# A change to a kernel

A Trainium2 kernel in raw Bass. Each change is traced through the code before it is run; then its result is given, and at the end why.

## The inputs

From the reference program:

~~~python
kernel_name = 'mk_prb_d1_jaxref_r4_513f70'
~~~

The reference program's inputs, by name, type and shape:

~~~text
L0_attn_x: float32 [1, 2048, 512]
L0_attn_slope_rate: float32 [16, 1, 1]
L0_attn_W_qkvu: float32 [2048, 512]
L0_attn_W_out: float32 [512, 512]
L0_ffn_w_router: float32 [512]
L0_ffn_wq: float32 [512, 2048]
L0_ffn_bq: float32 [2048]
L0_ffn_wk: float32 [512, 1024]
L0_ffn_bk: float32 [1024]
L0_ffn_wv: float32 [512, 1024]
L0_ffn_bv: float32 [1024]
L0_ffn_wo: float32 [2048, 512]
L0_ffn_w_gate: float32 [512, 2048]
L0_ffn_w_up: float32 [512, 2048]
L0_ffn_w_down: float32 [2048, 512]
L0_ffn_ln1_w: float32 [512]
L0_ffn_ln2_w: float32 [512]
~~~

## The kernel

This version passes the check below. Parts that the changes do not touch are left out, as marked.

~~~python
import math
import concourse.bass as bass
from concourse import mybir
from contextlib import ExitStack
P = 128
N_TOK, DM = 2048, 512
NH, DH = 16, 32
NK = DM // P
GROUP = 256
G = N_TOK // GROUP
CH = GROUP // P
N_TILES = N_TOK // P
SEL = N_TOK // 8
NS = SEL // P
FH, FKV, FD = 16, 8, 128
NPROJ = 8
PER_SLOT = NPROJ // CH
XT_AHEAD = 4
NX, NXN, NXR = 3, 4, 3
KB = 1024
def build(nc, x, WT, WoT, s_hid, s_head, w_router, wq, bq, wk, bk, wv, bv, wo, w_gate, w_up,
# ... lines 22 to 24 left out
    V, S, T, Q = nc.vector, nc.scalar, nc.tensor, nc.gpsimd
# ... lines 26 to 32 left out
    with ctx:
        start_of_sbuf, end_of_sbuf = nc.sbuf_base + 31 & ~31, nc.sbuf_usable_end
        def at(name, kb, shape, dt=f32):
            offset = start_of_sbuf + int(kb * KB)
            size = math.prod(shape[1:]) * (2 if dt == bf16 else 4)
            assert offset + size <= end_of_sbuf, name
# ... lines 39 to 45 stand in the diff
        KR = at("KR", 64, [P, FKV, SEL])
        x1, delta = (at(n, kb, [P, NS, DM]) for n, kb in (("x1", 64), ("delta", 68)))
        KT, QT, VT, UT = ([at(f"{n}{p}", 80 + 16 * p + 4 * i, [P, CH, DM] if n == "VT" else [P, NK, GROUP]) for p in range(2)]
                          for i, n in enumerate(("KT", "QT", "VT", "UT")))
        raw_w = {q: at(f"raw_{q}", kb, [P, NK, DM]) for q, kb in (("K", 80), ("V", 88), ("Q", 96), ("U", 104))}
        staged = at("staged", 80, [P, 2, 2 * SEL])
        rope1, rope2 = (at(n, kb, [P, 2, SEL]) for n, kb in (("rope1", 88), ("rope2", 90)))
# ... lines 53 to 59 stand in the diff
        one_hot = at("one_hot", 120, [P, N_TILES, SEL], bf16)
        ties = at("ties", 128, [P, N_TOK], bf16)
        XA = at("XA", 132, [P, 2, DM])
        hs = at("hs", 132, [P, NS, DM])
# ... lines 64 to 75 left out
        DEC, A = (at(n, kb, [P, NH, P]) for n, kb in (("DEC", 158), ("A", 166)))
        QD, KD = at("QD", 174, [P, NK, P]), at("KD", 176, [P, DM])
        qdec, sq = (at(n, kb, [P, NK, P]) for n, kb in (("qdec", 178), ("sq", 180)))
        state, state_dec = (at(n, kb, [P, NK, DH]) for n, kb in (("state", 184), ("state_dec", 186)))
        kdec = at("kdec", 182, [P, DM])
        uo = at("uo", 190, [P, 2, NK, P])
# ... lines 82 to 112 left out
        score_all, n_ge, n_gt, n_eq, rank, chosen, place, before = (col(N_TILES) for _ in range(8))
# ... lines 114 to 120 left out
        source = {"K": wide(wk), "V": wide(wv), "Q": wide(wq), "O": tall(wo), "G": wide(w_gate), "U": wide(w_up),
                  "D": tall(w_down)}
        order = ["K0", "V0", "Q0", "V1", "Q1", "K1", "Q2", "O0", "Q3", "O1", "O2", "O3",
                 "G0", "U0", "G1", "U1", "D0", "G2", "U2", "D1", "G3", "U3", "D2", "D3"]
        block_of = {k: n for n, k in enumerate(order)}
        def halves(b):
            return whi[b % 3], wlo[b % 3]
        units = [("K0", 0), ("V0", 0), ("K0", 1), ("V0", 1), ("Q0", 0), ("V1", 0), ("Q0", 1), ("V1", 1)]
        units += [(k, p) for k in ("Q1", "K1", "Q2", "Q3") for p in range(2)]
        in_chunks = 8
        unit_of_step = {0: 8, 1: 9, 2: 10, 3: 11, 4: 12, 5: 13, 7: 14, 8: 15}
# ... lines 132 to 141 stand in the diff
        def unit_needed(h):
            kv = h // (FH // FKV)
            return max(units.index((f"Q{h // 4}", h % 4 // 2)), units.index((f"K{kv // 4}", kv % 4 // 2))) + 1
# ... lines 145 to 152 left out
        def kq_count(u):
            return sum(units[n][0][0] != "V" for n in range(u + 1))
# ... lines 155 to 161 stand in the diff
        def ranked(N, position):
# ... lines 163 to 169 stand in the diff
            return B[6] if M == 1 else turn_bank
        def tiles4(ap):
            return ap.rearrange("p (k m) -> p k m", k=4)
        def chunk(tiles, N):
            return tiles[N // CH % 2][:, :, N % CH * P:(N % CH + 1) * P]
        def sems(names):
            return [ctx.enter_context(nc.semaphore(n)) for n in names.split()]
        class Chain:
            def __init__(self, eng, done):
                self.eng, self.done, self.n = eng, done, 0
            def link(self, ins):
                self.n += 1
# ... lines 182 to 189 stand in the diff
        w_raw = dict(zip("VU", sems("w_raw_v w_raw_u")))
        picked, scattered = sems("picked scattered")
        consts, iota_ok, masks_ok, tok_ok, lag_ok = sems("consts iota_ok masks_ok tok_ok lag_ok")
        decays_ok, dec_ok, causal_ok = sems("decays_ok dec_ok causal_ok")
        k_w_hi, k_w_lo, q_w_hi, q_w_lo, v_w_hi, v_w_lo = sems("k_w_hi k_w_lo q_w_hi q_w_lo v_w_hi v_w_lo")
        u_w_hi, u_w_lo, o_w_hi, o_w_lo = sems("u_w_hi u_w_lo o_w_hi o_w_lo")
        var_ok, rstd_ok, xn_ok, score_ok, gains_ok = sems("var_ok rstd_ok xn_ok score_ok gains_ok")
        xt_ps, xt_hi, xt_lo, proj_ps, proj_sb = sems("xt_ps xt_hi xt_lo proj_ps proj_sb")
        q_dec, kt_ps, k_dec = sems("q_dec kt_ps k_dec")
        s_ps, masked, inter_ps, kv_ps, pv_ps = sems("s_ps masked inter_ps kv_ps pv_ps")
        state_dk, state_ok, uo_ok, sq_ok, sum_sq, rms_ps, ms_ok, r_ok = sems(
            "state_dk state_ok uo_ok sq_ok sum_sq rms_ps ms_ok r_ok")
        uo_hi, uo_lo, out_ps, base_ok, final_ok = sems("uo_hi uo_lo out_ps base_ok final_ok")
        turned_ps, turned_ok, compared, tied, counted = sems("turned_ps turned_ok compared tied counted")
        rank_ok, cnt_ps, oh_ok, idx_ps, idx_ok, pick_read = sems("rank_ok cnt_ps oh_ok idx_ps idx_ok pick_read")
        dve_chain, pool_chain, state_zero = sems("dve_chain pool_chain state_zero")
        fw_hi, fw_lo = sems("fw_hi fw_lo")
        var_s_ok, r_s_ok, hs_ok, ht_ps, tab_ps = sems("var_s_ok r_s_ok hs_ok ht_ps tab_ps")
        cs_ok, ht_hi, ht_lo, sel_ok = sems("cs_ok ht_hi ht_lo sel_ok")
        unit_ps, unit_b, rope_ok, value_ok = sems("unit_ps unit_b rope_ok value_ok")
        sc_ps, sm_ok, exp_ok, pn_ok, pt_ps, pt_ok = sems("sc_ps sm_ok exp_ok pn_ok pt_ps pt_ok")
        sum_ok, ot_ps, ot_hi, ot_lo, wo_ps = sems("sum_ok ot_ps ot_hi ot_lo wo_ps")
        gate_exp, gate_ok = sems("gate_exp gate_ok")
        ao_ok, g_ps, u_ps, sg_ok, mt_ok, mt_hi, mt_lo = sems("ao_ok g_ps u_ps sg_ok mt_ok mt_hi mt_lo")
        down_ps, delta_ok = sems("down_ps delta_ok")
# ... lines 215 to 230 left out
        def _(sp):
# ... lines 232 to 235 left out
            def store_xn(M):
                sp.wait_ge(xn_ok, M + 1)
                sp.dma_start(xn_t[M], XN[M % NXN][:]).then_inc(xn_out[M % NXN], 16)
            def load_xn(M):
                sp.wait_ge(xn_out[M % NXN], 16 * (M // NXN + 1))
                if M >= NXN + 2:
                    sp.wait_ge(xt_ps, M - 1)
                sp.dma_start(XA[:, M % 2, :], xn_t[M]).then_inc(xa_in[M % 2], 16)
            def store_uo(N):
                sp.wait_ge(uo_ok, N + 1)
                sp.dma_start(uo_all[N], uo[:, N % 2].rearrange("p k m -> p (k m)")).then_inc(uo_out[N % 2], 16)
            def load_uo(N):
                if N < 2:
                    sp.wait_ge(ht_ps, 2), sp.wait_ge(sel_ok, NS)
                else:
                    sp.wait_ge(uo_lo, N - 1)
                sp.wait_ge(uo_out[N % 2], 16 * (N // 2 + 1))
                sp.dma_start(UR[:, N % 2].rearrange("p k m -> p (k m)"), uo_all[N]).then_inc(ur_in[N % 2], 16)
            def load_x_again(N):
                if N < 2:
                    sp.wait_ge(tab_ps, 1)
                elif N < NXR:
                    for c in range(2):
                        sp.wait_ge(uo_out[c], 16 * N_TILES // 2)
                else:
                    sp.wait_ge(stored[N % NXR], 16 * (N // NXR))
                sp.dma_start(XR[N % NXR][:], x_t[N]).then_inc(xr_in[N % NXR], 16)
            def store(N):
                sp.wait_ge(final_ok, N + 1)
# ... lines 265 to 275 stand in the diff
            load_x(1)
            for k in range(NK):
                sp.dma_start(raw_w["K"][:, k, :], WT_v[:, k, DM:2 * DM]).then_inc(w_raw_k[k], 16)
            load_x(2)
            for k in range(NK):
                sp.dma_start(raw_w["Q"][:, k, :], WT_v[:, k, 0:DM]).then_inc(w_raw_q[k], 16)
            load_x(3)
            sp.dma_start(raw_w["V"][:], WT_v[:, :, 2 * DM:3 * DM]).then_inc(w_raw["V"], 16)
            sp.dma_start(wr_b[:], w_router.partition_broadcast(P)).then_inc(wr_in, 16)
            sp.dma_start(raw_w["U"][:], WT_v[:, :, 3 * DM:4 * DM]).then_inc(w_raw["U"], 16)
            load_x(4)
            for M in range(NXN):
                store_xn(M)
# ... lines 289 to 299 stand in the diff
                if N == RANK - 1:
                    sp.wait_ge(turned_ok, 1)
                    sp.dma_start(scores_t, score_rows[:]).then_inc(score_out, 16)
                    sp.wait_ge(score_out, 16), sp.wait_ge(xn_ok, N_TILES)
                    for s in range(NXN):
                        sp.wait_ge(xn_out[s], 16 * (N_TILES // NXN))
                    sp.dma_start(s_bc[:], scores.partition_broadcast(P)).then_inc(sbc_in, 16)
                if N == RANK + 2:
                    for dst, src in ((bqkv[:, 0:FKV], bk), (bqkv[:, FKV:FKV + FH], bq), (bqkv[:, FKV + FH:], bv),
                                     (ln12[:, 0, :], ln1), (ln12[:, 1, :], ln2)):
                        sp.dma_start(dst, src).then_inc(part_in, 16)
# ... lines 311 to 342 stand in the diff
                sp.wait_ge(stored[c], 16 * len(range(c, N_TILES, NXR)))
        @block.scalar
        def _(act):
            def first_weights_hi(q, loaded, done, quarters):
                for k in quarters:
                    act.wait_ge(loaded[k], 16)
                    S.activation(W_SPLIT[q][0][:, k, :], raw_w[q][:, k, :], ACT.Copy).then_inc(done, 1)
            def weights_hi(q, high):
                act.wait_ge(w_raw[q], 16)
                for k in range(NK):
                    S.activation(W_SPLIT[q][0][:, k, :], raw_w[q][:, k, :], ACT.Copy).then_inc(high, 1)
            def out_weights_hi():
                act.wait_ge(out_w_in, 16)
                S.activation(Woh[:], raw_out[:], ACT.Copy).then_inc(o_w_hi, 1)
            def xt_high(M):
                act.wait_ge(xt_ps, M + 1)
                act.wait_ge(proj_ps, NPROJ * max(M // CH - 1, 0))
                bank = xt_bank(M)
                S.activation(xTh[:, M // CH % 2, :, M % CH * P:(M % CH + 1) * P], tiles4(bank[:]), ACT.Copy)\
                    .then_inc(xt_hi, 1)
            def evacuate(tile):
# ... lines 364 to 366 left out
                if j == 0:
# ... lines 368 to 374 left out
                    if name == "U":
                        act.wait_ge(v_w_lo, NK), act.wait_ge(u_w_lo, NK), act.wait_ge(uo_ok, used)
# ... lines 377 to 380 left out
                S.activation(dst, B[2 + tile % 2][:], ACT.Silu if name in "KQ" else ACT.Copy).then_inc(proj_sb, 1)
# ... lines 382 to 386 left out
            def mean_square(N):
                act.wait_ge(rms_ps, N + 1)
                S.activation(ms_all[:, N:N + 1], out_bank[:, 0:1], ACT.Identity, bias=eps_rms).then_inc(ms_ok, 1)
            def decay_tables(part):
                act.wait_ge(iota_ok, 3), act.wait_ge(lag_ok, 1), act.wait_ge(shead_in, 16)
                if part == 1:
# ... lines 393 to 395 left out
                    S.activation(bdec, shid, ACT.Exp, scale=-float(P))
                    S.activation(KD[:].rearrange("p (h d) -> p h d", h=NH), shead.unsqueeze(2).to_broadcast([P, NH, DH]),
                                 ACT.Exp, scale=age).then_inc(decays_ok, 1)
                for h in (range(0, 6), range(6, 8), range(8, NH))[part]:
# ... lines 400 to 408 stand in the diff
                    act.wait_ge(ht_ps, NK // 2 * n + k // 2 + 1)
                    if n and k == 0:
                        act.wait_ge(unit_ps, len(units))
                    ins = S.activation(HTh[:, k, :], B[k // 2][:, (k % 2) * SEL:(k % 2 + 1) * SEL], ACT.Copy,
# ... lines 413 to 415 left out
            def unit_values(u):
                act.wait_ge(unit_ps, u + 1)
                S.activation(unit_dst(u), job_bank("unit", u)[:], ACT.Copy).then_inc(value_ok, 1)
            def split_uo(N):
                act.wait_ge(ur_in[N % 2], 16 * (N // 2 + 1))
                if N >= 2:
                    act.wait_ge(uo_lo, N - 1), act.wait_ge(out_ps, N - 1)
                if N == 1:
                    act.wait_ge(state_ok, N_TILES - 1)
                S.activation(uoh[N % 2][:], UR[:, N % 2], ACT.Copy).then_inc(uo_hi, 1)
# ... lines 426 to 442 left out
            for N in slots_of_chunks:
# ... lines 444 to 448 left out
                if N == -2:
                    weights_hi("V", v_w_hi)
# ... lines 451 to 461 stand in the diff
                if N == -2:
                    weights_hi("U", u_w_hi)
# ... lines 464 to 484 stand in the diff
                act.wait_ge(xr_in[N % NXR], 16 * (N // NXR + 1)), act.wait_ge(gains_ok, 1)
                S.activation(XR[N % NXR][:], XR[N % NXR][:], ACT.Identity, scale=gain[:, N:N + 1],
                             bias=shift[:, N:N + 1]).then_inc(base_ok, 1)
            def normalised(h):
# ... lines 489 to 491 left out
                for t, cols in ((0, slice(0, P)), (1, slice(P, 3 * P))):
                    ins = S.activation(PN[:, h % 2, cols], PR[:, h % 2, cols], ACT.Copy, scale=pinv[:, h % 2, t:t + 1])
# ... lines 494 to 501 stand in the diff
                        act.wait_ge(pn_ok, h - 1)
                    for t, cols in ((0, slice(0, P)), (1, slice(P, 3 * P))):
# ... lines 504 to 509 stand in the diff
                        act.wait_ge(ot_ps, p - 1)
# ... lines 511 to 518 stand in the diff
                    act.wait_ge(ot_ps, g + 1)
                    if g >= 2:
                        act.wait_ge(wo_ps, g - 1)
                    S.activation(OTh[:, g % 2, :], B[5][:, 0:SEL], ACT.Identity, bias=value_bias(g)).then_inc(ot_hi, 1)
            act.wait_ge(var_s_ok, 2)
            act.wait_ge(gate_ok, 1)
            for t in range(NS):
                ins = S.activation(ao[:, t, :], B[6 + t][:], ACT.Copy, scale=gate[:, t:t + 1])
            ins.then_inc(ao_ok, 1)
            split_uo(late_outs[2])
            base(late_outs[0])
            base(late_outs[1])
            hidden_high(1)
            block_hi(block_of["G1"])
            base(late_outs[2])
            for j in range(4):
                for p in range(2):
# ... lines 536 to 539 left out
                    S.activation(sg[:, m % 2, :], B[m % 2][:], ACT.Silu).then_inc(sg_ok, 1)
                block_hi(block_of[f"G{j}"] + 3) if block_of[f"G{j}"] + 3 < len(order) else None
                for p in range(2):
                    m = 2 * j + p
                    act.wait_ge(mt_ok, m + 1)
                    S.activation(MTh[j][:, 2 * p:2 * p + 2, :].rearrange("p h m -> p (h m)"), staged[:, m % 2, :],
                                 ACT.Copy).then_inc(mt_hi, 1)
# ... lines 547 to 550 left out
        def _(dve):
# ... lines 552 to 579 left out
            def xt_low(M):
                at = slice(M % CH * P, (M % CH + 1) * P)
                dve.wait_ge(xt_hi, M + 1)
                V.tensor_tensor(xTl[:, M // CH % 2, :, at], tiles4(xt_bank(M)[:]), xTh[:, M // CH % 2, :, at].bitcast(f32),
                                ALU.subtract).then_inc(xt_lo, 1)
# ... lines 585 to 623 left out
            def token_indices():
                dve.wait_ge(idx_ps, 1)
                V.tensor_copy(idx_f, pick_bank[:, 0:2 * NS]).then_inc(pick_read, 1)
# ... lines 627 to 632 left out
            def mask(N):
                dve.wait_ge(s_ps, N + 1), dve.wait_ge(pv_ps, N), dve.wait_ge(dec_ok, 1)
                for r in range(4):
                    heads = slice(NK * r, NK * r + NK)
                    V.tensor_tensor(A[:, heads, :], tiles4(score_banks[r][:]), DEC[:, heads, :], ALU.mult)\
                        .then_inc(masked, 1)
            def key_decayed(N):
                dve.wait_ge(kt_ps, N + 1), dve.wait_ge(kv_ps, N)
                V.tensor_tensor(kdec[:], turn_bank[:], KD[:], ALU.mult).then_inc(k_dec, 1)
            def new_state(N):
                dve.wait_ge(kv_ps, N + 1), dve.wait_ge(state_dk, N + 1)
                V.tensor_tensor(state[:], turn_bank[:, 0:P].rearrange("p (k e) -> p k e", k=NK), state_dec[:], ALU.add)\
                    .then_inc(state_ok, 1)
            def gated(N):
# ... lines 647 to 653 stand in the diff
                                op=ALU.add).then_inc(sum_sq, 1)
            def normed(n, src):
                for t in range(NS):
# ... lines 657 to 659 left out
                V.tensor_scalar(ms_s, sumsq, 1.0 / DM, 1e-6, ALU.mult, ALU.add).then_inc(var_s_ok, 1)
# ... lines 661 to 664 left out
            def hidden_low(n):
                for k in range(NK):
                    dve.wait_ge(ht_hi, NK // 2 * n + k // 2 + 1)
                    V.scalar_tensor_tensor(out=HTl[:, k, :], in0=B[k // 2][:, (k % 2) * SEL:(k % 2 + 1) * SEL],
                                           scalar=ln12[:, n, k:k + 1], in1=HTh[:, k, :].bitcast(f32), op0=ALU.mult,
                                           op1=ALU.subtract).then_inc(ht_lo, 1)
            def rotations():
                dve.wait_ge(tab_ps, 1)
                V.tensor_copy(CS[:].rearrange("p a m -> p (a m)"), tab_bank[:]).then_inc(cs_ok, 1)
# ... lines 674 to 708 left out
            def uo_low(N):
                dve.wait_ge(uo_hi, N + 1)
                if N >= 2:
                    dve.wait_ge(out_ps, N - 1)
                if N == 1:
                    dve.wait_ge(state_ok, N_TILES - 1)
                low_of(uol[N % 2][:], UR[:, N % 2], uoh[N % 2][:], uo_lo)
            def final(N):
                dve.wait_ge(out_ps, N + 1), dve.wait_ge(base_ok, N + 1), dve.wait_ge(r_ok, 1)
                V.scalar_tensor_tensor(out=XR[N % NXR][:], in0=job_bank("out", N)[:], scalar=r_all[:, N:N + 1],
                                       in1=XR[N % NXR][:], op0=ALU.mult, op1=ALU.add).then_inc(final_ok, 1)
# ... lines 720 to 738 left out
            for M in range(NXN):
                router(M)
            dve.wait_ge(decays_ok, 4), dve.wait_ge(masks_ok, 2)
            V.tensor_tensor(DEC[:], DEC[:], tri[:].unsqueeze(1).to_broadcast([P, NH, P]), ALU.mult).then_inc(dec_ok, 1)
# ... lines 743 to 748 stand in the diff
                    choose_tokens()
                if N == HIDDEN:
                    dve.wait_ge(picked, 16 * 2 * NS)
# ... lines 752 to 761 left out
                    gains()
                    scores_turned()
# ... lines 764 to 772 stand in the diff
                if N < N_TILES - CH:
                    in_position(N, 2)
# ... lines 775 to 788 left out
            for h in range(STEPS):
                g = h - PV_AT
                if h < FH:
# ... lines 792 to 794 left out
                    for t, cols in ((0, slice(0, P)), (1, slice(P, 3 * P))):
                        ins = V.tensor_tensor_reduce(out=SM[:, h % 2, cols], in0=B[h % 2][:, cols], in1=causal[:, cols],
# ... lines 797 to 804 stand in the diff
                        dve.wait_ge(pn_ok, h - 1)
# ... lines 806 to 813 stand in the diff
                        dve.wait_ge(wo_ps, g - 1)
                    V.scalar_tensor_tensor(out=OTl[:, g % 2, :], in0=B[5][:, 0:SEL], scalar=value_bias(g),
                                           in1=OTh[:, g % 2, :].bitcast(f32), op0=ALU.add, op1=ALU.subtract)\
# ... lines 817 to 822 left out
            for t in range(NS):
                ins = V.tensor_tensor(x1[:, t, :], xsn[:, t, :], B[6 + t][:], ALU.add)
            ch.link(ins)
            normed(1, x1)
            uo_low(late_outs[2])
            final(late_outs[0])
            hidden_low(1)
            for N in late_outs[1:]:
                final(N)
# ... lines 832 to 845 left out
            for t in range(NS):
                dve.wait_ge(down_ps, 4 + t)
                V.scalar_tensor_tensor(out=delta[:, t, :], in0=B[6 + t][:], scalar=gate[:, t:t + 1], in1=ao[:, t, :],
                                       op0=ALU.mult, op1=ALU.add).then_inc(delta_ok, 1)
        @block.gpsimd
        def _(pool):
# ... lines 852 to 880 left out
            def out_rms():
                pool.wait_ge(ms_ok, N_TILES)
                Q.tensor_tensor(r_all, ms_all, minus_half, ALU.pow).then_inc(r_ok, 1)
            def rows_rms(n):
                pool.wait_ge(var_s_ok, n + 1), pool.wait_ge(hs_ok, n)
                Q.tensor_tensor(r_s, ms_s, minus_half[:, 0:NS], ALU.pow).then_inc(r_s_ok, 1)
# ... lines 887 to 891 left out
            def q_decayed(N):
                pool.wait_ge(inter_ps, N), pool.wait_ge(decays_ok, 3), pool.wait_ge(proj_sb, NPROJ * (N // CH) + 4)
                Q.tensor_tensor(qdec[:], chunk(QT, N), QD[:], ALU.mult).then_inc(q_dec, 1)
# ... lines 895 to 898 left out
            def gather():
                pool.wait_ge(idx_ok, 1)
                for t in range(NS):
                    for dst, src in ((xsn[:, t, :], xn_all), (tab[:, t * 2 * FD:(t + 1) * 2 * FD], rope)):
                        Q.indirect_dma_start(out=dst, out_offset=None, in_=src,
                                             in_offset=bass.IndirectOffsetOnAxis(ap=idx[:, t:t + 1], axis=0))\
                            .then_inc(picked, 16)
            def block_lo(b):
# ... lines 907 to 913 stand in the diff
            ln_rstd(range(CH, NXN))
            for N in slots_of_chunks:
# ... lines 916 to 921 left out
                if N == INDEX:
# ... lines 923 to 932 stand in the diff
                    Q.memset(causal[:], 0.0).then_inc(causal_ok, 1)
                    pool.wait_ge(causal_ok, 1)
                    for blk in (0, 2):
                        Q.affine_select(out=causal[:, blk * P:(blk + 1) * P], in_=causal[:, blk * P:(blk + 1) * P],
# ... lines 937 to 945 left out
            for t in range(NS):
                pool.wait_ge(delta_ok, t + 1)
                if t == 0:
                    for c in range(NXR):
                        pool.wait_ge(stored[c], 16 * len(range(c, N_TILES, NXR)))
                Q.indirect_dma_start(out=out, out_offset=bass.IndirectOffsetOnAxis(ap=idx[:, t:t + 1], axis=0),
                                     in_=delta[:, t, :], in_offset=None, compute_op=ALU.add).then_inc(scattered, 16)
            pool.wait_ge(scattered, 16 * NS)
        @block.tensor
        def _(pe):
# ... lines 956 to 960 left out
            def transposed(M):
                pe.wait_ge(masks_ok, 1)
                if M < NXN:
                    pe.wait_ge(xn_ok, M + 1)
                    rows = XN[M]
                else:
                    pe.wait_ge(xa_in[M % 2], 16 * ((M - NXN) // 2 + 1))
                    rows = XA[:, M % 2, :]
                if M >= 2:
                    pe.wait_ge(xt_lo, M), pe.wait_ge(k_dec, max(M - XT_AHEAD + 1, 0))
                for k in range(NK):
                    ins = T.transpose(xt_bank(M)[:, k * P:(k + 1) * P], rows[:, k * P:(k + 1) * P], ident[:])
                ins.then_inc(xt_ps, 1)
            def project(tile):
# ... lines 975 to 977 left out
                if i == 0:
                    pe.wait_ge(xt_lo, CH * (g + 1))
                if g == 0 and j == 0 and name in "VU":
                    pe.wait_ge(v_w_lo if name == "V" else u_w_lo, NK)
                if tile >= 2:
                    pe.wait_ge(proj_sb, tile - 1)
                bank = B[2 + tile % 2]
                steps = 3 * NK
                for step in range(steps):
# ... lines 987 to 991 left out
                    else:
                        for m in (2 * step, 2 * step + 1):
# ... lines 994 to 998 left out
                            ins = T.matmul(bank[:, half * GROUP:(half + 1) * GROUP], w[:, k, cols], xt[:, g % 2, k, :],
                                           start=m % steps == 0, stop=m % steps == steps - 1)
                    if step == steps - 1:
# ... lines 1002 to 1007 stand in the diff
                    pe.wait_ge(pick_read, 1)
# ... lines 1009 to 1012 left out
                for j in range(NK):
                    for r in range(4):
                        rows = slice(DH * r, DH * r + DH)
# ... lines 1016 to 1018 left out
            def rms(N):
                pe.wait_ge(sum_sq, N + 1), pe.wait_ge(consts, 1)
                T.matmul(out_bank[:, 0:1], sq_sum[:], mean1, start=True, stop=True).then_inc(rms_ps, 1)
            def project_out(N):
                pe.wait_ge(o_w_hi, 1), pe.wait_ge(o_w_lo, 1), pe.wait_ge(uo_hi, N + 1), pe.wait_ge(uo_lo, N + 1)
                bank_free(("out", N))
                for k in range(NK):
                    ins = split_matmuls(job_bank("out", N)[:], (uoh[N % 2][:, k, :], uol[N % 2][:, k, :]), (Woh[:, k, :], Wol[:, k, :]),
                                        k == 0, k == NK - 1)
                ins.then_inc(out_ps, 1)
            def keys_turned(N):
                pe.wait_ge(xt_lo, min(N + XT_AHEAD, N_TILES)), pe.wait_ge(state_ok, N)
                for k in range(NK):
                    ins = T.transpose(turn_bank[:, k * P:(k + 1) * P], chunk(KT, N)[:, k, :], ident[:])
# ... lines 1033 to 1050 stand in the diff
                for h in range(NH):
                    j, r = h // 4, h % 4
                    cols = slice(DH * h, DH * h + DH)
# ... lines 1054 to 1056 left out
            def scores_turned():
                pe.wait_ge(score_ok, N_TILES), pe.wait_ge(masked, 4 * RANK)
                T.transpose(pick_bank[0:N_TILES, 0:P], score_all, ident[:]).then_inc(turned_ps, 1)
            def count_chosen():
                pe.wait_ge(rank_ok, 1), pe.wait_ge(tok_ok, 1), pe.wait_ge(masked, 4 * CHOOSE + 4)
# ... lines 1062 to 1064 left out
            def index_chosen():
                pe.wait_ge(oh_ok, 1), pe.wait_ge(masked, 4 * INDEX + 4)
# ... lines 1067 to 1070 left out
                ins.then_inc(idx_ps, 1)
            def rotations_turned():
                pe.wait_ge(picked, 16 * 2 * NS), pe.wait_ge(masked, 4 * HIDDEN + 4)
# ... lines 1074 to 1101 left out
            def pair(bank, b, p):
                high, low = halves(b)
# ... lines 1104 to 1109 left out
            def unit(u):
# ... lines 1111 to 1114 left out
                bank = job_bank("unit", u)
                if k[0] == "V":
                    high, low = halves(b)
                    for n in range(NK):
                        rows = slice(p * P, (p + 1) * P)
# ... lines 1120 to 1139 left out
            awake(6)
            for N in slots_of_chunks:
# ... lines 1142 to 1149 stand in the diff
                in_position(N, 0)
                if N < N_TILES - 1:
# ... lines 1152 to 1166 left out
                    hidden_transposed(0)
                attend(N)
# ... lines 1169 to 1175 stand in the diff
                    pe.wait_ge(rope_ok, kq_count(unit_needed(h) - 1)), pe.wait_ge(masked, 4 * N_TILES)
                    if h >= 2:
                        pe.wait_ge(sm_ok, h - 1)
                    for rows, width, at in ((slice(0, P), P, 0), (slice(P, SEL), SEL, P)):
                        ins = T.matmul(B[h % 2][:, at:at + width], QR[h // 4][:, h % 4, rows], KR[:, kv, 0:width],
                                       start=True, stop=True)
# ... lines 1182 to 1195 stand in the diff
                    cols = slice(kv % 4 * FD, (kv % 4 + 1) * FD)
                    pe.wait_ge(value_ok, value_count(units.index((f"V{kv // 4}", 1))))
# ... lines 1198 to 1202 left out
                if g >= 0:
                    b = block_of[f"O{g // 4}"]
                    high, low = halves(b)
# ... lines 1206 to 1208 left out
                    for t in range(NS):
                        rows = slice(t * P, (t + 1) * P)
# ... lines 1211 to 1230 left out
            def down(j):
                b = block_of[f"D{j}"]
                high, low = halves(b)
# ... lines 1234 to 1237 left out
                for t in range(NS):
                    rows = slice(t * P, (t + 1) * P)
# ... lines 1240 to 1250 left out
def kernel(**inputs):
    import numpy as np
    import concourse.bacc as bacc
    from concourse.bass_utils import run_bass_kernel_spmd as run
    W = {k: np.asarray(v) for k, v in inputs.items()}
# ... lines 1256 to 1267 stand in the diff
    }
    data["bq"], data["bk"], data["bv"] = (tile_major(data[n], m) for n, m in (("bq", FH), ("bk", FKV), ("bv", FKV)))
    data = {"in_" + k: np.ascontiguousarray(v) for k, v in data.items()}
# ... lines 1271 to 1280 left out
~~~

## The check

Each version is built for the chip and then run in the instruction-level simulator with its race detector on. The run must end, and the outputs must be finite and agree with the reference within bounds. A version can fail by a data race, a semaphore race, a deadlock, NaN or inf, wrong values, a read of memory that it has not written, or a refusal by the build. The simulator fills memory that was never written with NaN and refuses most reads of bytes that still belong to an earlier tile.

## Change 1, to the kernel above

~~~diff
--- before.py
+++ after.py
@@ -39,7 +39,7 @@
             return nc.alloc_sbuf_tensor_at(name, shape, dt, offset=offset)
         W_SPLIT = {q: tuple(at(f"W{q}{part}", 16 * n + 8 * i, [P, NK, DM], f32r) for i, part in enumerate("hl"))
                    for n, q in enumerate("KQVU")}
-        raw = [at(f"raw{i}", 8 * i, [P, 4, DM]) for i in range(2)]
+        raw = [at(f"raw{i}", kb, [P, 4, DM]) for i, kb in enumerate((124, 0, 8))]
         whi = [at(f"whi{i}", 16 + 16 * i, [P, 4, DM], f32r) for i in range(3)]
         wlo = [at(f"wlo{i}", 24 + 16 * i, [P, 4, DM], f32r) for i in range(3)]
         xTh, xTl = (at(n, kb, [P, 2, NK, GROUP], f32r) for n, kb in (("xTh", 64), ("xTl", 72)))
@@ -53,7 +53,7 @@
         QR = [at(f"QR{i}", kb, [P, 4, SEL]) for i, kb in enumerate((112, 158, 96, 104))]
         MTh, MTl = ([at(f"MT{i}{part}", kb, [P, 4, SEL], f32r) for i, kb in enumerate(homes)]
                     for part, homes in (("h", (112, 158, 96, 104)), ("l", (116, 162, 100, 108))))
-        VA = [at(f"VA{i}", kb, [P, NS, DM]) for i, kb in enumerate((92, 124))]
+        VA = [at(f"VA{i}", kb, [P, NS, DM]) for i, kb in enumerate((92, 120))]
         X = at("X", 120, [P, NX, DM])
         XN = [at(f"XN{i}", kb, [P, DM]) for i, kb in enumerate((126, 128, 130, 212))]
         s_bc = at("s_bc", 120, [P, N_TOK])
@@ -132,10 +132,12 @@
         PT_AT, PV_AT, WO_AT = 2, 3, 4
         STEPS = FH + WO_AT
         late_outs = (13, 14, 15)
+        out_steps = [1, 2, 3, 4, 5, 6, 7, 9, 10, 11, 12, 13, 14]
+        out_at = {h: n for n, h in enumerate(out_steps)}
         bank_jobs = [("unit", u) for u in range(in_chunks)]
         for h in range(STEPS):
             bank_jobs += [("unit", unit_of_step[h])] if h in unit_of_step else []
-            bank_jobs += [("out", h)] if h < late_outs[0] else []
+            bank_jobs += [("out", out_at[h])] if h in out_at else []
         bank_jobs += [("out", N) for N in late_outs]
         def job_bank(kind, n):
             return B[2 + bank_jobs.index((kind, n)) % 2]
@@ -155,7 +157,7 @@
         def value_count(u):
             return u + 1 - kq_count(u)
         hi_after = {0: "Q2", 2: "O0", 4: "Q3", 6: "O1", 8: "O2", 9: "O3", 12: "G0", 16: "U0"}
-        load_at = {0: "O0", 1: "Q3", 3: "O1", 5: "O2", 7: "O3", 9: "G0", 10: "U0", 13: "G1", 17: "U1"}
+        load_at = {0: "Q3", 1: "O1", 3: "O2", 5: "O3", 7: "G0", 9: "U0", 10: "G1", 13: "U1", 17: "D0"}
         def ln_tiles(N):
             return [M for M in (2 * N + 7, 2 * N + 8) if NXN <= M < N_TILES]
         RANK, CHOOSE, INDEX, HIDDEN = 6, 10, 11, 12
@@ -163,7 +165,13 @@
             return 4 * (N - RANK) + position if RANK <= N < RANK + N_TILES // 4 else None
         B = [ctx.enter_context(nc.psum_tensor(f"bank{i}", [P, 512], f32)) for i in range(8)]
         score_banks = [B[0], B[1], B[6], B[7]]
-        out_bank, turn_bank, pick_bank, tab_bank = B[4], B[5], B[0], B[6]
+        out_bank, side_bank, turn_bank, pick_bank, tab_bank = B[4], B[7], B[5], B[0], B[6]
+        def sum_of(j):
+            return (out_bank, side_bank)[j % 2][:, j // 2 * P:(j // 2 + 1) * P]
+        def column_of(h):
+            return (h % 4 + h // 4 % 2) % 4
+        def two_blocks(bank):
+            return bank[:, 0:2 * P].rearrange("p (k m) -> p k m", k=2)
         def by_row(h):
             return NK * (h % 4) + h // 4
         def xt_bank(M):
@@ -182,8 +190,8 @@
                 ins.then_inc(self.done, 1)
                 self.eng.wait_ge(self.done, self.n)
         x_in, xn_out = sems("x_in_0 x_in_1 x_in_2"), sems("xn_out_0 xn_out_1 xn_out_2 xn_out_3")
-        xa_in, uo_out, ur_in, raw_in = (sems(f"{n}_even {n}_odd") for n in ("xa_in", "uo_out", "ur_in", "raw_in"))
-        xr_in, stored = (sems(f"{n}_0 {n}_1 {n}_2") for n in ("xr_in", "stored"))
+        xa_in, uo_out, ur_in = (sems(f"{n}_even {n}_odd") for n in ("xa_in", "uo_out", "ur_in"))
+        xr_in, stored, raw_in = (sems(f"{n}_0 {n}_1 {n}_2") for n in ("xr_in", "stored", "raw_in"))
         shead_in, shid_in, wr_in, sbc_in, score_out = sems("shead_in shid_in wr_in sbc_in score_out")
         part_in, out_w_in = sems("part_in out_w_in")
         w_raw_k, w_raw_q = sems("w_k_0 w_k_1 w_k_2 w_k_3"), sems("w_q_0 w_q_1 w_q_2 w_q_3")
@@ -265,11 +273,13 @@
                 sp.dma_start(out_t[N], XR[N % NXR][:]).then_inc(stored[N % NXR], 16)
             def load_block(b):
                 k = order[b]
-                if b < 2:
+                if b == 0:
+                    sp.wait_ge(idx_ps, 1)
+                elif b < 3:
                     sp.wait_ge(proj_ps, NPROJ * (G - 1) + 2)
                 else:
-                    sp.wait_ge(fw_lo, b - 1)
-                sp.dma_start(raw[b % 2][:], source[k[0]](int(k[1]))).then_inc(raw_in[b % 2], 16)
+                    sp.wait_ge(fw_lo, b - 2)
+                sp.dma_start(raw[b % 3][:], source[k[0]](int(k[1]))).then_inc(raw_in[b % 3], 16)
             sp.dma_start(shead, s_head.partition_broadcast(P)).then_inc(shead_in, 16)
             sp.dma_start(shid, s_hid).then_inc(shid_in, 16)
             load_x(0)
@@ -289,11 +299,13 @@
             load_x(NXN + 1)
             sp.dma_start(raw_out[:], WoT_v).then_inc(out_w_in, 16)
             for N in slots_of_chunks:
+                if N == -1:
+                    load_xn(N + XT_AHEAD + 1)
                 for M in ln_tiles(N):
-                    store_xn(M)
                     if M + 2 < N_TILES:
                         load_x(M + 2)
-                if NXN <= N + XT_AHEAD + 1 < N_TILES:
+                    store_xn(M)
+                if NXN < N + XT_AHEAD + 1 < N_TILES:
                     load_xn(N + XT_AHEAD + 1)
                 if N >= 1:
                     store_uo(N - 1)
@@ -311,32 +323,33 @@
                 if N == N_TILES - 4:
                     load_block(0)
                     load_block(1)
+                    load_block(2)
                 if N == N_TILES - 3:
-                    load_block(2)
+                    load_block(3)
                 if N == N_TILES - 2:
-                    load_block(3)
+                    load_block(4)
                     load_uo(0)
                     load_uo(1)
                     load_x_again(0)
                     load_x_again(1)
-                    load_block(4)
                 if N == N_TILES - 1:
                     load_block(5)
+                    load_block(6)
             store_uo(N_TILES - 1)
-            load_block(6)
-            load_uo(2)
+            load_block(7)
             for h in range(STEPS):
-                if h + 3 < N_TILES:
-                    load_uo(h + 3)
-                if h < late_outs[0]:
-                    store(h)
-                if h + 2 < N_TILES:
-                    load_x_again(h + 2)
+                if h in out_at:
+                    n = out_at[h]
+                    load_uo(n + 2)
+                    store(n)
+                    load_x_again(n + 2)
+                    if h == out_steps[-1]:
+                        load_uo(n + 3), load_x_again(n + 3)
                 if h in load_at:
                     load_block(block_of[load_at[h]])
-            for b in range(block_of["U1"] + 1, len(order)):
+            for b in range(block_of["D0"] + 1, len(order)):
                 load_block(b)
-                if b == block_of["U1"] + 1:
+                if b == block_of["D0"] + 1:
                     for N in late_outs:
                         store(N)
             for c in range(NXR):
@@ -400,9 +413,9 @@
                     ins = S.activation(DEC[:, by_row(h), :], lag[:], ACT.Exp, scale=shead[:, h:h + 1])
                 ins.then_inc(decays_ok, 1)
             def block_hi(b):
-                act.wait_ge(raw_in[b % 2], 16 * (b // 2 + 1))
+                act.wait_ge(raw_in[b % 3], 16 * (b // 3 + 1))
                 act.wait_ge(*last_use(b))
-                S.activation(halves(b)[0][:], raw[b % 2][:], ACT.Copy).then_inc(fw_hi, 1)
+                S.activation(halves(b)[0][:], raw[b % 3][:], ACT.Copy).then_inc(fw_hi, 1)
             def hidden_high(n):
                 act.wait_ge(part_in, 16 * 5)
                 for k in range(NK):
@@ -451,11 +464,10 @@
                 in_position(N, 1, tiles)
                 if N >= 1:
                     mean_square(N - 1)
+                if N == N_TILES - 3:
+                    block_hi(1)
                 if N == N_TILES - 2:
-                    block_hi(2)
-                if N == N_TILES - 1:
-                    block_hi(4)
-                    split_uo(0)
+                    block_hi(3)
                 if N + XT_AHEAD < N_TILES:
                     xt_high(N + XT_AHEAD)
                 count_marks(ranked(N, 1))
@@ -464,21 +476,23 @@
                 in_position(N, 2, tiles)
                 if N == HIDDEN:
                     hidden_high(0)
-                if N == N_TILES - 3:
-                    block_hi(1)
+                if N == N_TILES - 1:
+                    block_hi(5)
                 if N == 1:
                     out_weights_hi()
                 if N >= 0:
                     act.wait_ge(uo_ok, N + 1)
                     act.wait_ge(sum_sq, N)
-                    S.activation(sq[:], tiles4(out_bank[:]), ACT.Square).then_inc(sq_ok, 1)
+                    for odd, bank in enumerate((out_bank, side_bank)):
+                        ins = S.activation(sq[:, odd::2, :], two_blocks(bank), ACT.Square)
+                    ins.then_inc(sq_ok, 1)
                 count_marks(ranked(N, 2))
-                if N == N_TILES - 2:
-                    block_hi(3)
                 in_position(N, 3, tiles)
                 count_marks(ranked(N, 3))
-            mean_square(N_TILES - 1)
-            block_hi(5)
+                if N == N_TILES - 3:
+                    block_hi(2)
+                if N == N_TILES - 2:
+                    block_hi(4)
             act.wait_ge(sel_ok, NS)
             S.activation(gate, sel_score, ACT.Exp, scale=-1.0).then_inc(gate_exp, 1)
             def base(N):
@@ -494,8 +508,12 @@
                 ins.then_inc(pn_ok, 1)
             for h in range(STEPS):
                 p, g = h - PT_AT, h - PV_AT
-                if h < late_outs[1]:
-                    split_uo(h + 1)
+                if h == 0:
+                    split_uo(0)
+                if h in out_at:
+                    split_uo(out_at[h] + 1)
+                if h == out_steps[-1] + 1:
+                    split_uo(late_outs[1])
                 if h < FH:
                     act.wait_ge(sm_ok, h + 1)
                     if h >= 2:
@@ -504,6 +522,8 @@
                         ins = S.activation(PR[:, h % 2, cols], SM[:, h % 2, cols], ACT.Exp, scale=-1.0,
                                            bias=ntop[:, h % 2, t:t + 1], accum_out=psum_[:, h % 2, t:t + 1])
                     ins.then_inc(exp_ok, 1)
+                if h == 0:
+                    mean_square(N_TILES - 1)
                 if 0 <= p < FH:
                     act.wait_ge(pt_ps, p + 1)
                     if p >= 2:
@@ -511,8 +531,8 @@
                     S.activation(PT[:, p % 2, :], B[4][:, 0:3 * P], ACT.Copy).then_inc(pt_ok, 1)
                 if h < FH:
                     normalised(h)
-                if h < late_outs[0]:
-                    base(h)
+                if h in out_at:
+                    base(out_at[h])
                 if h in hi_after:
                     block_hi(block_of[hi_after[h]])
                 if 0 <= g < FH:
@@ -647,7 +667,9 @@
                 dve.wait_ge(pv_ps, N + 1)
                 if N >= 2:
                     dve.wait_ge(uo_out[N % 2], 16 * (N // 2))
-                V.tensor_tensor(uo[:, N % 2], tiles4(out_bank[:]), chunk(UT, N), ALU.mult).then_inc(uo_ok, 1)
+                for odd, bank in enumerate((out_bank, side_bank)):
+                    ins = V.tensor_tensor(uo[:, N % 2, odd::2, :], two_blocks(bank), chunk(UT, N)[:, odd::2, :], ALU.mult)
+                ins.then_inc(uo_ok, 1)
             def squares_summed(N):
                 dve.wait_ge(sq_ok, N + 1), dve.wait_ge(rms_ps, N)
                 V.tensor_reduce(out=sq_sum[:], in_=sq[:].rearrange("p k m -> p m k"), axis=mybir.AxisListType.X,
@@ -743,6 +765,8 @@
             for N in slots_of_chunks:
                 if N >= 0:
                     mask(N)
+                if N == -1:
+                    xt_low(N + XT_AHEAD)
                 if N >= 1:
                     squares_summed(N - 1)
                 if N == CHOOSE:
@@ -764,9 +788,7 @@
                 if N == INDEX:
                     token_indices()
                 in_position(N, 1)
-                if N == N_TILES - 1:
-                    uo_low(0)
-                if CH < N + XT_AHEAD < N_TILES:
+                if CH + 1 < N + XT_AHEAD < N_TILES:
                     xt_low(N + XT_AHEAD)
                 if N == CHOOSE:
                     place_tokens()
@@ -797,8 +819,12 @@
                                                      scale=-(float(FD) ** -0.5), scalar=3.0e38, op0=ALU.add,
                                                      op1=ALU.min, accum_out=ntop[:, h % 2, t:t + 1])
                     ins.then_inc(sm_ok, 1)
-                if h < late_outs[1]:
-                    uo_low(h + 1)
+                if h == 0:
+                    uo_low(0)
+                if h in out_at:
+                    uo_low(out_at[h] + 1)
+                if h == out_steps[-1] + 1:
+                    uo_low(late_outs[1])
                 if h < FH:
                     dve.wait_ge(exp_ok, h + 1)
                     if h >= 2:
@@ -806,8 +832,8 @@
                     V.reciprocal(pinv[:, h % 2, :], psum_[:, h % 2, :]).then_inc(sum_ok, 1)
                 if h in unit_of_step:
                     stage(unit_of_step[h])
-                if h < late_outs[0]:
-                    final(h)
+                if h in out_at:
+                    final(out_at[h])
                 if 0 <= g < FH:
                     dve.wait_ge(ot_hi, g + 1)
                     if g >= 2:
@@ -907,7 +933,7 @@
                 pool.wait_ge(fw_hi, b + 1)
                 high, low = halves(b)
                 for k in range(4):
-                    ins = Q.tensor_tensor(low[:, k, :], raw[b % 2][:, k, :], high[:, k, :].bitcast(f32), ALU.subtract)
+                    ins = Q.tensor_tensor(low[:, k, :], raw[b % 3][:, k, :], high[:, k, :].bitcast(f32), ALU.subtract)
                 ins.then_inc(fw_lo, 1)
             ln_rstd(range(CH))
             Q.memset(state[:], 0.0).then_inc(state_zero, 1)
@@ -923,10 +949,9 @@
                     gather()
                 if N >= N_TILES - 3:
                     block_lo(2 * (N - (N_TILES - 3)))
+                    block_lo(2 * (N - (N_TILES - 3)) + 1)
                 if -1 <= N < N_TILES - 1:
                     state_decayed(N + 1)
-                if N >= N_TILES - 3:
-                    block_lo(2 * (N - (N_TILES - 3)) + 1)
                 if N == 1:
                     out_weights_lo()
                 if N == 0:
@@ -1002,6 +1027,7 @@
                         ins.then_inc(proj_ps, 1)
             def score(N):
                 pe.wait_ge(proj_sb, NPROJ * (N // CH) + 4), pe.wait_ge(masked, 4 * N)
+                pe.wait_ge(uo_ok, N), pe.wait_ge(sq_ok, N)
                 if N == RANK:
                     pe.wait_ge(turned_ok, 1)
                 if N == CHOOSE + 1:
@@ -1033,18 +1059,18 @@
                 ins.then_inc(kt_ps, 1)
             def attend(N):
                 pe.wait_ge(q_dec, N + 1), pe.wait_ge(state_ok, N), pe.wait_ge(state_zero, 1), pe.wait_ge(ms_ok, N)
+                pe.wait_ge(proj_sb, NPROJ * (N // CH) + 6), pe.wait_ge(masked, 4 * N + 4)
+                for pair in (0, 2):
+                    for r in range(4):
+                        for j in (pair, pair + 1):
+                            rows, c = slice(DH * r, DH * r + DH), DH * column_of(4 * j + r)
+                            ins = T.matmul(sum_of(j)[c:c + DH], state[rows, j, :], qdec[rows, j, :], start=pair == 0,
+                                           stop=False, skip_group_check=True)
+                ins.then_inc(inter_ps, 1)
                 for h in range(NH):
-                    j, r = h // 4, h % 4
-                    rows = slice(DH * r, DH * r + DH)
-                    ins = T.matmul(out_bank[rows, j * P:(j + 1) * P], state[rows, j, :], qdec[rows, j, :], start=j == 0,
-                                   stop=False, skip_group_check=True)
-                ins.then_inc(inter_ps, 1)
-                pe.wait_ge(proj_sb, NPROJ * (N // CH) + 6), pe.wait_ge(masked, 4 * N + 4)
-                for h in range(NH):
-                    j, r = h // 4, h % 4
-                    ins = T.matmul(out_bank[DH * r:DH * r + DH, j * P:(j + 1) * P],
-                                   VT[N // CH % 2][:, N % CH, DH * h:DH * h + DH], A[:, by_row(h), :], start=False,
-                                   stop=True, skip_group_check=True)
+                    c = DH * column_of(h)
+                    ins = T.matmul(sum_of(h // 4)[c:c + DH], VT[N // CH % 2][:, N % CH, DH * h:DH * h + DH],
+                                   A[:, by_row(h), :], start=False, stop=True, skip_group_check=True)
                 ins.then_inc(pv_ps, 1)
             def new_keys_values(N):
                 pe.wait_ge(k_dec, N + 1), pe.wait_ge(xt_lo, min(N + XT_AHEAD + 1, N_TILES))
@@ -1142,8 +1168,11 @@
                 if N < 0:
                     in_position(N, 0)
                     in_position(N, 1)
-                    transposed(N + XT_AHEAD)
+                    if N == -1:
+                        transposed(N + XT_AHEAD)
                     in_position(N, 2)
+                    if N == -2:
+                        transposed(N + XT_AHEAD)
                     in_position(N, 3)
                     continue
                 score(N)
@@ -1169,7 +1198,6 @@
                 if N < N_TILES - 1:
                     new_keys_values(N)
                 in_position(N, 3)
-            rms(N_TILES - 1)
             for h in range(STEPS):
                 if h < FH:
                     kv = h // (FH // FKV)
@@ -1182,14 +1210,16 @@
                     ins.then_inc(sc_ps, 1)
                 if h in unit_of_step:
                     unit(unit_of_step[h])
+                if h == 0:
+                    rms(N_TILES - 1)
                 p = h - PT_AT
                 if 0 <= p < FH:
                     pe.wait_ge(pn_ok, p + 1), pe.wait_ge(pt_ok, p), pe.wait_ge(ms_ok, N_TILES)
                     for n in range(3):
                         ins = T.transpose(B[4][:, n * P:(n + 1) * P], PN[:, p % 2, n * P:(n + 1) * P], ident[:])
                     ins.then_inc(pt_ps, 1)
-                if h < late_outs[0]:
-                    project_out(h)
+                if h in out_at:
+                    project_out(out_at[h])
                 g = h - PV_AT
                 if 0 <= g < FH:
                     kv = g // (FH // FKV)
@@ -1256,12 +1286,16 @@
     slopes = W["L0_attn_slope_rate"].reshape(NH)
     per_feature = np.repeat(slopes, DH)
     tile_major = lambda a, n: a.reshape(n, P).T
+    own = np.arange(DM).reshape(NK, 4, DH)
+    turned = np.concatenate([np.roll(own[j], j % 2, axis=0).ravel() for j in range(NK)])
+    qkvu = W["L0_attn_W_qkvu"]
+    qkvu = np.concatenate([qkvu[:3 * DM], qkvu[3 * DM:][turned]])
     freq = (np.float32(1.0) / np.float32(10000.0) ** (np.arange(0, FD, 2, dtype=np.float32) / np.float32(FD)))
     angle = np.arange(N_TOK, dtype=np.float32)[:, None] * freq.astype(np.float32)
     cos, sin = np.cos(angle.astype(np.float64)), np.sin(angle.astype(np.float64))
     rope = np.concatenate([cos, cos, sin, -sin], axis=1).astype(np.float32)
     data = {
-        "x": W["L0_attn_x"].reshape(N_TOK, DM), "WT": W["L0_attn_W_qkvu"].T, "WoT": W["L0_attn_W_out"].T,
+        "x": W["L0_attn_x"].reshape(N_TOK, DM), "WT": qkvu.T, "WoT": W["L0_attn_W_out"][:, turned].T,
         "s_hid": tile_major(per_feature, NK), "s_head": slopes,
         **{n: W["L0_ffn_" + n] for n in _NAMES},
         "ln1": tile_major(W["L0_ffn_ln1_w"], NK), "ln2": tile_major(W["L0_ffn_ln2_w"], NK), "rope": rope,
~~~

### Trace

1. The hunks in order.
   - `raw` becomes three 8 KiB buffers at KB 124, 0, 8, with `b % 3` and three `raw_in` semaphores.
   - `VA[1]` moves from 124 to 120.
   - `out_steps`/`out_at` place 13 output tiles at steps 1..7 and 9..14; `bank_jobs` follows; `load_at` shifts.
   - `side_bank = B[7]`, `sum_of`, `column_of` and `two_blocks` are new.
   - `load_block` has new waits, and the SP order of loads and stores changes.
   - ACT: `block_hi` placement, two-part Square, `split_uo` and `mean_square` moved.
   - DVE: two-part `gated`, `xt_low` at N=-1 moved, `uo_low` and `final` moved.
   - Pool: `block_lo` uses `b % 3`, and both calls precede `state_decayed`.
   - PE: `score` waits for `uo_ok` and `sq_ok`; `attend` is rewritten; `transposed` and `rms` move.
   - Host: U rows and Wo columns are permuted by `turned`.

2. Host permutation. `sum_of(j)` puts block j in bank j%2 at column block j//2. Head h=4j+r goes to quadrant `column_of(h)` = (r + j%2)%4. `np.roll(own[j], j%2, axis=0)` puts old row r at new position r+j%2, so U features sit where the sums land. `W_out[:, turned].T` permutes the contraction rows alike. RMS is a sum over all features. The index arrays agree.

3. Accumulation bits in `attend`. `start=pair == 0` covers j=0 and j=1. For r=0..3, j=0 writes B[4] quadrant r and j=1 writes B[7] quadrant (r+1)%4. Each bank × quadrant gets one start, at columns 0..127. Pair 2 writes columns 128..255 without start; the start cleared those bits, so it overwrites. The value matmuls then add with start=False. In B[7], j=3 has the same quadrants as j=1. Sums are right.

4. Row tiles sharing a bank. The Trainium skill's PSUM page says two TensorE writes from different row tiles of one tiling mode into one bank × quadrant collide. State rows r give row tile r. In pair 0, B[7] quadrant q is written by r=q-1; in pair 2 by j=3 with the same r. So each quadrant has one row tile through the state matmuls. The value matmuls contract 128 rows over all row groups, as in the old code, whose quadrant also met one row tile then the full array. Old order had row=column=r; the new one differs in placement.

5. B[7] sharing with scores. `score_banks` includes B[7] at r=3. `attend(N)` now waits `masked >= 4N+4` before its first write, so all four mask reads are finished. `score(N)` waits `uo_ok >= N` and `sq_ok >= N`, closing reads of B[7] for tile N-1. Does anything else use B[7] in the loop? `tab_bank` is B[6], `pick_bank` is B[0], and `xt_bank` resolves to B[6] or B[5] in the printed tail. `in_position` and `count_marks` have hidden operands. `hidden_high` reads B[k//2], i.e. B[0] and B[1]. B[7] as `job_bank` is excluded.

6. Does the wait order deadlock? `score(N)` needs `sq_ok >= N`, from Square(N-1) on ACT, after `uo_ok(N-1)`. ACT Square(N-1) sits in slot N-1 after `xt_high(N-1+4)`, requiring `xt_ps >= N+4`, i.e. transposed(N+3), in PE slot N-1. ACT also waits `sum_sq >= N-1`, produced by `squares_summed(N-2)` in DVE slot N-1 after `mask(N-1)`. These all need `score(N-1)`, and nothing from PE slot N. In slot N-1 the ACT `evacuate` calls use projections of the same slot. DVE `gated(N-1)` needs `pv_ps >= N`. No PE slot N work is required, unless a left-out call shifts one; none is shown.

7. Bank readers on two engines. Square and `gated` both read B[4] and B[7]. ACT waits `uo_ok >= N+1`, incremented on the second `gated` instruction, which follows the first on DVE in order. The single semaphore covers both. Next `attend(N+1)` writes B[4] after `ms_ok >= N+1`, so the mean is read, and `sq_ok` earlier. The rms matmul writes `out_bank[:,0:1]` after `sum_sq`, itself after `sq_ok`. Its start clears bits in B[4] only, ahead of the next starts. For the last tile, `rms(15)` now comes after `unit(8)` and the step-0 scores. The transposes into B[4] first occur at p=0, h=2, and wait `ms_ok >= 16`. ACT `mean_square(15)` is at h=0, after exp(0). Exp(0) needs DVE sm(0), needing `sc_ps`, issued before `rms`. DVE `squares_summed(15)` is in left-out lines between the loop and the steps; the context had `rms` before the loop, so its provider lies before step 0 or hidden. B[0]/B[1] scores at h=0 do not touch it.

8. `raw[0]` at 124..132. Residents are X 120..126, XN0 126, XN1 128, XN2 130, `s_bc` 120..128, `one_hot` 120..128 (16 × 256 × 2 = 8192 bytes), and `ties` 128..132. `load_block(0)` waits `idx_ps >= 1`; index matmuls read `one_hot` and follow `oh_ok`. `s_bc` is read and `ties` written by the ranking, before `rank_ok`, hence before. At slot 12 SP issues it. idx_ps comes at slot INDEX=11. `XA` at 132..136 is outside. `raw[0]` formerly was 0..8 and had the `proj_ps` wait; block 0 no longer needs it.

9. `VA[1]` at 120..124 (256 × 512 over 128 = 2 × 512 × 4 = 4096 bytes). Overlap with `raw[0]` at 124..132: none. The old home at 124 would collide; the move avoids it. V1 units 5 and 7 write it after `one_hot` is done, and `QR[0]` at 112..116 and `MTl[0]` at 116..120 are clear.

10. `raw[1]`, `raw[2]` at 0 and 8 overlay K weights; blocks 1 and 2 wait `proj_ps >= 8*7+2 = 58`. Previously both old buffers at 0 and 8 used that same count. In group 7, does K finish in tiles 0 and 1? `proj_sb` waits give QT by +4, and VT by +6, so K and Q lie in the first four; K hi and lo at 0..16 were released at +2. That count still covers both. `fw_lo >= b-2` for b>=3: the previous user is block b-3, whose low makes `fw_lo = b-2`. Correct. `raw_in` count 16*(b//3+1): b=3 on semaphore 0 gives 32. Correct.

11. `whi`/`wlo` homes: `whi[0]` 16..24, `wlo[0]` 24..32 overlay Q weights; `whi[1]` and `wlo[1]` 32..48 overlay V; `whi[2]` and `wlo[2]` 48..64 overlay U. `block_hi(1)` moved earlier in slot 13, from after the middle to before `xt_high`; `block_hi(2)` from slot 14 to the end of slot 13. `block_hi(0)` and its place are hidden. All go through `last_use(b)`, hidden. With group 7 projections run during slots 12 and 13 (PER_SLOT 4, groups running ahead by two slots), is V or U complete? Group 7's scores start at N=14, requiring `proj_sb` 60 by then, so projections to 64 lie at slots 12–13. Does `last_use` for b<3 wait projections? The printed lines cannot tell; old `block_hi(1)` in slot 13 already wrote 32..40, so it must.

12. Could `block_hi(1)` in slot 13 deadlock on a later projection? ACT would wait for V projections while the PE needs ACT evacuations later in that slot. PE tile needs `proj_sb >= tile-1`. Tiles 60,61 are V if K,Q,V,U order; slot 13 position 0 and 1 tiles would be 60 and 61. The new hunk comes just after `in_position(N, 1, tiles)`, which evacuates the second of the slot, so V's projections are already issued by PE before that evacuation. `block_hi(2)` needs U, tiles 62,63, and sits after `in_position(N, 3)`. The placement matches exactly.

13. Pool order: both `block_lo` before `state_decayed(N+1)`. In slot 13, Pool waits `fw_hi >= 2`, then does `state_decayed(14)`. `block_hi(1)` on ACT at slot 13 needs tile 61, PE position 1. Does PE reach position 1 without `state_decayed(14)`? That feeds `new_state(13)` → state_ok 14 → `keys_turned(14)`/`attend(14)`. PE position 1 of slot 13 precedes them. In slot 14, `block_hi(3)` needs `fw_lo >= 1` through raw[0] and `last_use(3)`, likely block 0's unit (K0) completion. Units of the first chunks `in_chunks = 8` run in slots 14, 15. `halves(3)` reuses block 0, so ACT waits for K0 unit 2. Units (K0,0),(V0,0),(K0,1),(V0,1) fill slot 14's four positions presumably; `block_hi(3)` sits after position 1 of ACT, while K0's second unit is at position 2 of PE. Slot 14 has no projection evacuations left.

14. Does that block? PE position 2 of slot 14 follows which PE work? `attend(14)` sits between the positions and needs `q_dec`, masks and state; all independent of ACT's later items, except `ms_ok >= 14`, from `mean_square(13)` on ACT in slot 14, before `block_hi(3)`. Pool `q_decayed(14)` must be issued ahead of `block_lo(2)`; it waits fw_hi 3, met at slot 13's end. Then `block_lo(3)` waits `fw_hi >= 4`, before `state_decayed(15)`, which only `new_state(14)` awaits. DVE `new_state(14)` may block `stage` copies of later units. Units wait `bank_free`, two banks alternating: unit 2 needs unit 0's bank freed by DVE `stage(0)` at an earlier position. Unit 2 then issues before new_state if position 2 precedes `new_keys_values`, as the printed PE order shows only position 3 after it. That closes unless hidden placement differs. Old order already put `block_lo(2)` ahead.

15. Slot 15: `block_hi(5)` after ACT position 2; block 5 Q1 halves index 2, last used by Q... block 2 = V1? No: order is K0,V0,Q0,V1,Q1,K1; `halves(5)` reuses Q0's, units 4 and 6, PE positions 0 and 2 of slot 15. `block_hi(4)` reuses V0, units 1 and 3, end of slot 14. Placements again match. Pool `block_lo(4)`, `block_lo(5)` follow without `state_decayed`. `square(15)` on ACT comes after `block_hi(5)`; what PE slot 15 needs of ACT, `ms_ok 15` among it, is given earlier.

16. Steps: `load_x_again(n+2)`, `XR` slot (n+2)%3 = (n-1)%3, waits stored of n-1, issued at the previous step. `load_uo(n+2)` waits `uo_lo >= n+1`; DVE gives `uo_low(n+1)` at the step of out n, after `uo_low(0)` at step 0. For n=0, `uo_low(1)` at h=1. SP at h=1 reaches `load_uo(2)` with `uo_lo >= 1`. After n=12: `load_uo(14)` waits uo_lo 13, given; `load_uo(15)` waits `uo_lo >= 14`, from `uo_low(13)` at h=14. `split_uo(14)` at h=15 and `late_outs[2]` later. Counts close. SP loads: before h=0 blocks 0..7, `load_at` 8..16: Q3,O1,O2,O3,G0,U0,G1,U1,D0. Order indices 8,9,10,11,12,13,14,15,16; consecutive. `load_block(16)` waits fw_lo 14, i.e. block 13 (U0), `hi_after` 16. Good at h=17. `load_block(14)` at h=10 waits fw_lo 12, O3 block 11 at h=9. `load_block(15)` at h=13 waits G0, h=12. At h=7, block 12 waits fw_lo 10, block 9 (O1) at h=6. Good.

17. `xr_in` slots: `load_x_again(2)` waits `uo_out` 128 each; `store_uo(15)` is issued earlier. XR homes are unprinted and unchanged, though `XR[0]`,`XR[1]` load in slot 14 as before.

18. Start: at N=-1 SP loads XA for M=3+1... N+5 = 4? `load_xn(4)` waits `xn_out[1] >= 32` for 4//3... NXN=4 so 4%4=0, count 32, needing `store_xn(4)`. `NXN < N+5` excludes only N=-1, where N+5=4=NXN; `ln_tiles(-2)` = 3,4 stores 4 in slot -2, so it is satisfied. Then x loads precede stores: X slots are freed by hidden waits in `load_x(M+2)`, possibly needing xn(M-1), not the store. `load_x` of slot (M+2)%3 = (M-1)%3 needs only tile M-1's normalisation, already stored. It closes.

19. `transposed(3)` at N=-1 before position 2; at N=-2 `transposed(2)` moves after position 2. It uses B[6] or B[5] and waits `xt_lo >= M`. DVE `xt_low(3)` moves early at N=-1, and `CH + 1 < N + 4` then excludes it later; N=-2 gives M=2, excluded by CH both before and after, so a left-out or printed call handles it as before. ACT `xt_high(2)` follows position 1 at N=-2 and waits for `xt_ps >= 3`. PE position 2 at N=-2 now precedes transposed(2): its project needs `proj_sb >= tile-1`. With PE position 2 as tile 2, that is proj_sb 1, and ACT evacuated 0 and 1. It closes.

20. Forecast: the riskiest new access is the sharing of B[7], closed by `pe.wait_ge(uo_ok, N), pe.wait_ge(sq_ok, N)` in `score` and `masked, 4 * N + 4` at the top of `attend`. No printed line yields a fault; the remaining risk lies in hidden `last_use` and units.

Verdict before the run: it passes the check (chance of passing: 77 in 100).

### Result

The version passed the check. It also gave the right result on a Trainium2 chip.

## Why change 1 passed

A near version deadlocked:

~~~text
DeadlockException: Deadlock detected!
simulate(): machine quiescent with 17 timeline(s) still parked — deadlock:
  core 0 I-1334: parked on SemWait { wait: SyncWait { sync_type: semaphore, id: 112, ant_name: Some("ur_in_odd"), wait_mode: sem_ge_imm, wait_value: Some(128), wait_reg: None }, receive_overhead_ns: 4 }
  core 0 I-2579: parked on SemWait { wait: SyncWait { sync_type: semaphore, id: 185, ant_name: Some("uo_hi"), wait_mode: sem_ge_imm, wait_value: Some(16), wait_reg: None }, receive_overhead_ns: 11 }
[cut]
~~~

From that version to this one:

~~~diff
--- before.py
+++ after.py
@@ -338,5 +338,4 @@
             store_uo(N_TILES - 1)
             load_block(7)
-            late_loads = range(late_outs[0] + 2, N_TILES)
             for h in range(STEPS):
                 if h in out_at:
@@ -345,4 +344,6 @@
                     store(n)
                     load_x_again(n + 2)
+                    if h == out_steps[-1]:
+                        load_uo(n + 3), load_x_again(n + 3)
                 if h in load_at:
                     load_block(block_of[load_at[h]])
@@ -352,6 +353,4 @@
                     for N in late_outs:
                         store(N)
-                        if N + 2 in late_loads:
-                            load_uo(N + 2), load_x_again(N + 2)
             for c in range(NXR):
                 sp.wait_ge(stored[c], 16 * len(range(c, N_TILES, NXR)))
@@ -514,4 +513,6 @@
                 if h in out_at:
                     split_uo(out_at[h] + 1)
+                if h == out_steps[-1] + 1:
+                    split_uo(late_outs[1])
                 if h < FH:
                     act.wait_ge(sm_ok, h + 1)
@@ -545,5 +546,4 @@
                 ins = S.activation(ao[:, t, :], B[6 + t][:], ACT.Copy, scale=gate[:, t:t + 1])
             ins.then_inc(ao_ok, 1)
-            split_uo(late_outs[1])
             split_uo(late_outs[2])
             base(late_outs[0])
@@ -824,4 +824,6 @@
                 if h in out_at:
                     uo_low(out_at[h] + 1)
+                if h == out_steps[-1] + 1:
+                    uo_low(late_outs[1])
                 if h < FH:
                     dve.wait_ge(exp_ok, h + 1)
@@ -849,5 +851,4 @@
             ch.link(ins)
             normed(1, x1)
-            uo_low(late_outs[1])
             uo_low(late_outs[2])
             final(late_outs[0])
~~~

The tail's supply of tile 15 is the easiest place to break. ACT runs `split_uo(late_outs[2])` before `base(late_outs[0])` and `block_hi(block_of["G1"])`. It waits for `ur_in_odd` at 16 * (15 // 2 + 1) = 128, so SP must issue `load_uo(15)` before anything that depends on this tail.

The near version issued it beside the late `store(N)` calls, after `load_block(17)`. That block waits for `fw_lo` 15, which is G1's low part. G1's high part stands behind the parked ACT split. `store(13)` also needs `final(13)`, which DVE runs after `uo_low(15)`.

The message fits: one timeline parked on `ur_in_odd` 128, one on `uo_hi` 16. SP's own entry is cut, so its parking place is likely the `fw_lo` wait.

Now `if h == out_steps[-1]:` issues `load_uo(n + 3), load_x_again(n + 3)` at h=14, n=12. `load_uo(15)` needs `uo_lo` 14, given by `uo_low(13)` at h=14. It also needs `uo_out` odd 128, whose last store was issued before the steps. `load_x_again(15)` needs `stored[0]` 80, reached by tiles 0, 3, 6, 9 and 12. No wait leads back to the tail.

The deciding rule comes from the code: each engine's block runs in order, and the waits must form no cycle.

The trace in hindsight. The forecast was right. Step 16 decided it, with `uo_lo` 14 from `uo_low(13)` at h=14, though it did not follow `split_uo(15)`, `load_block(17)` and `store(13)` through the tail.

Step 13 is false: `state_decayed(14)` "feeds `new_state(13)`". With one increment per call it brings `state_dk` to 15, the count `new_state(14)` awaits. Step 14's "`state_decayed(15)`, which only `new_state(14)` awaits" is off by one likewise: its count is 16. Step 18's "`ln_tiles(-2)` = 3,4" is false: the filter `NXN <= M` leaves only 4. Step 15's "block 5 Q1" is false too: `order[5]` is K1, and Q1 is block 4; the halves index 2 still holds.

Steps 11 to 15 rested on the hidden `last_use` and unit placement, and step 19 on hidden calls. The pass settles those doubts for the simulator run, and the chip gave the right result.

To carry over. When a prefetch is moved on an in-order DMA-issuing engine, follow its first consumer and everything queued behind that consumer, and check that no wait ahead of the prefetch, block loads and stores included, depends on that queue.
